# Zero-fill of the shared scratch and y staging buffer in the expert phase, moved between engines and widened

A Trainium2 kernel in raw Bass, reviewed for correctness before it was run.

## The reference

~~~python
import numpy as np
import jax
import jax.numpy as jnp
def _softmax(x, axis=-1):
    return jax.nn.softmax(x, axis=axis)
def _gelu(x):
    return jax.nn.gelu(x, approximate=True)
def _silu(x):
    return jax.nn.silu(x)
def _sigmoid(x):
    return jax.nn.sigmoid(x)
def _layernorm(x, axis=-1, eps=1e-05):
    m = jnp.mean(x, axis=axis, keepdims=True)
    v = jnp.var(x, axis=axis, keepdims=True)
    return (x - m) / jnp.sqrt(v + eps)
def _scatter_add(tgt, idx, src, axis=0):
    return tgt.at[idx].add(src)
def _segment_sum(src, seg, n):
    return jax.ops.segment_sum(src, seg, n)
kernel_name = 'mk_early_fusion_embed_d1_tok_img512_r4_51fb14'
def setup_inputs(seed: int=0):
    np.random.seed(seed)
    _w = jnp.asarray
    def _rec_inputs():
        import jax
        import jax.numpy as jnp
        _rk = jax.random.key(seed)
        x = -0.000121822 + 0.999869 * jax.random.normal(jax.random.fold_in(_rk, 1), (64, 3, 196, 196), jnp.float32)
        x_txt = jax.random.randint(jax.random.fold_in(_rk, 51), (64, 32), 0, 64, jnp.int32)
        return (x, x_txt)
    x, x_txt = _rec_inputs()
    def _L0_tok_setup():
        import jax, jax.numpy as jnp
        import numpy as np
        B, C, H, N_P, HID = (64, 3, 196, 14, 128)
        P = H // N_P
        IN_DIM = C * P * P
        SEQ = N_P * N_P + 1
        def sinusoidal_position(length, d):
            pos = jnp.arange(length, dtype=jnp.float32)[:, None]
            i = jnp.arange(d)[None, :]
            angle = pos / jnp.power(10000.0, (2 * (i // 2)).astype(jnp.float32) / d)
            return jnp.where(i % 2 == 0, jnp.sin(angle), jnp.cos(angle)).astype(jnp.float32)
        key = jax.random.key(seed)
        k_img, k_w, k_b, k_tok = jax.random.split(key, 4)
        img = jax.random.normal(k_img, (B, C, H, H), dtype=jnp.float32)
        W = jax.random.normal(k_w, (HID, IN_DIM), dtype=jnp.float32) / np.sqrt(IN_DIM)
        b = jax.random.normal(k_b, (HID,), dtype=jnp.float32) * 0.01
        token = jax.random.uniform(k_tok, (1, HID), dtype=jnp.float32)
        pos = sinusoidal_position(SEQ, HID)
        return {'img': img, 'W': W, 'b': b, 'token': token, 'pos': pos}
    _L0_tok_all = _L0_tok_setup()
    _L0_tok_in = {k: v for k, v in _L0_tok_all.items() if k in ('W', 'b', 'token', 'pos')}
    del _L0_tok_all
    def _L0_txt_setup():
        import jax, jax.numpy as jnp
        import numpy as np
        HASH_VOCAB = 25000
        BASE = 257
        NGRAM_SIZES = (2, 3, 4)
        def _ngram_hash(tokens, n, vocab):
            B, S = tokens.shape
            padded = jnp.pad(tokens, ((0, 0), (n - 1, 0)))
            h = jnp.zeros((B, S), dtype=jnp.int32)
            for i in range(n):
                p = pow(BASE, n - 1 - i, vocab)
                h = h + padded[:, i:i + S] * jnp.int32(p)
            return h % vocab
        key = jax.random.key(seed)
        k1, k2, k3, k4 = jax.random.split(key, 4)
        tokens = jax.random.randint(k1, (8, 1024), 0, 64, dtype=jnp.int32)
        emb2 = jax.random.normal(k2, (HASH_VOCAB, 128), dtype=jnp.float32)
        emb3 = jax.random.normal(k3, (HASH_VOCAB, 128), dtype=jnp.float32)
        emb4 = jax.random.normal(k4, (HASH_VOCAB, 128), dtype=jnp.float32)
        return {'tokens': tokens, 'emb2': emb2, 'emb3': emb3, 'emb4': emb4}
    _L0_txt_all = _L0_txt_setup()
    _L0_txt_in = {k: v for k, v in _L0_txt_all.items() if k in ('emb2', 'emb3', 'emb4')}
    del _L0_txt_all
    def _L0_attn_setup():
        import math
        import jax, jax.numpy as jnp
        import numpy as np
        B, N, D = (32, 256, 128)
        E, S = (256, 128)
        key = jax.random.key(seed)
        ks = jax.random.split(key, 6)
        x = jax.random.normal(ks[0], (B, N, D), dtype=jnp.float32)
        w = jax.random.uniform(ks[1], (2 * N - 1,), dtype=jnp.float32)
        limit = math.sqrt(6.0 / (D + 2 * E + S))
        uv_w = jax.random.uniform(ks[2], (D, 2 * E + S), minval=-limit, maxval=limit, dtype=jnp.float32)
        o_w = jax.random.normal(ks[3], (E, D), dtype=jnp.float32) * 0.02
        gamma = jax.random.uniform(ks[4], (2, S), dtype=jnp.float32)
        beta = jax.random.uniform(ks[5], (2, S), dtype=jnp.float32)
        g = jnp.asarray(math.sqrt(D), dtype=jnp.float32)
        res_scale = jnp.ones((D,), dtype=jnp.float32)
        return {'x': x, 'w': w, 'uv_w': uv_w, 'o_w': o_w, 'gamma': gamma, 'beta': beta, 'g': g, 'res_scale': res_scale}
    _L0_attn_all = _L0_attn_setup()
    _L0_attn_in = {k: v for k, v in _L0_attn_all.items() if k in ('w', 'uv_w', 'o_w', 'gamma', 'beta', 'g', 'res_scale')}
    del _L0_attn_all
    def _L0_ffn_setup():
        import jax, jax.numpy as jnp
        import numpy as np
        B, S, D, F, E, NS, K = (2, 512, 128, 512, 8, 2, 2)
        key = jax.random.key(seed)
        ks = jax.random.split(key, 6)
        scale = 0.02
        def p(k, shape):
            return jax.random.normal(k, shape, jnp.float32) * scale
        return {'x': jax.random.normal(ks[0], (B, S, D), jnp.float32), 'gate_w': p(ks[1], (E, D)), 'gate_b': jnp.zeros((E,), jnp.float32), 'sw1': p(ks[2], (NS, F, D)), 'sb1': jnp.zeros((NS, F), jnp.float32), 'sw2': p(ks[3], (NS, D, F)), 'sb2': jnp.zeros((NS, D), jnp.float32), 'rw1': p(ks[4], (E, F, D)), 'rb1': jnp.zeros((E, F), jnp.float32), 'rw2': p(ks[5], (E, D, F)), 'rb2': jnp.zeros((E, D), jnp.float32)}
    _L0_ffn_all = _L0_ffn_setup()
    _L0_ffn_in = {k: v for k, v in _L0_ffn_all.items() if k in ('gate_w', 'gate_b', 'sw1', 'sb1', 'sw2', 'sb2', 'rw1', 'rb1', 'rw2', 'rb2')}
    del _L0_ffn_all
    return {'x': x, 'x_txt': x_txt, 'L0_tok_W': _L0_tok_in['W'], 'L0_tok_b': _L0_tok_in['b'], 'L0_tok_token': _L0_tok_in['token'], 'L0_tok_pos': _L0_tok_in['pos'], 'L0_txt_emb2': _L0_txt_in['emb2'], 'L0_txt_emb3': _L0_txt_in['emb3'], 'L0_txt_emb4': _L0_txt_in['emb4'], 'L0_attn_w': _L0_attn_in['w'], 'L0_attn_uv_w': _L0_attn_in['uv_w'], 'L0_attn_o_w': _L0_attn_in['o_w'], 'L0_attn_gamma': _L0_attn_in['gamma'], 'L0_attn_beta': _L0_attn_in['beta'], 'L0_attn_g': _L0_attn_in['g'], 'L0_attn_res_scale': _L0_attn_in['res_scale'], 'L0_ffn_gate_w': _L0_ffn_in['gate_w'], 'L0_ffn_gate_b': _L0_ffn_in['gate_b'], 'L0_ffn_sw1': _L0_ffn_in['sw1'], 'L0_ffn_sb1': _L0_ffn_in['sb1'], 'L0_ffn_sw2': _L0_ffn_in['sw2'], 'L0_ffn_sb2': _L0_ffn_in['sb2'], 'L0_ffn_rw1': _L0_ffn_in['rw1'], 'L0_ffn_rb1': _L0_ffn_in['rb1'], 'L0_ffn_rw2': _L0_ffn_in['rw2'], 'L0_ffn_rb2': _L0_ffn_in['rb2']}
def reference(x, x_txt, L0_tok_W, L0_tok_b, L0_tok_token, L0_tok_pos, L0_txt_emb2, L0_txt_emb3, L0_txt_emb4, L0_attn_w, L0_attn_uv_w, L0_attn_o_w, L0_attn_gamma, L0_attn_beta, L0_attn_g, L0_attn_res_scale, L0_ffn_gate_w, L0_ffn_gate_b, L0_ffn_sw1, L0_ffn_sb1, L0_ffn_sw2, L0_ffn_sb2, L0_ffn_rw1, L0_ffn_rb1, L0_ffn_rw2, L0_ffn_rb2):
    import jax
    import jax.numpy as jnp
    def _L0_tok_ref(img, W, b, token, pos):
        import jax, jax.numpy as jnp
        import numpy as np
        B, C, H, N_P, HID = (64, 3, 196, 14, 128)
        P = H // N_P
        IN_DIM = C * P * P
        SEQ = N_P * N_P + 1
        def sinusoidal_position(length, d):
            pos = jnp.arange(length, dtype=jnp.float32)[:, None]
            i = jnp.arange(d)[None, :]
            angle = pos / jnp.power(10000.0, (2 * (i // 2)).astype(jnp.float32) / d)
            return jnp.where(i % 2 == 0, jnp.sin(angle), jnp.cos(angle)).astype(jnp.float32)
        Bn = img.shape[0]
        patches = img.reshape(Bn, C, N_P, P, N_P, P)
        patches = patches.transpose(0, 2, 4, 1, 3, 5).reshape(Bn, N_P * N_P, IN_DIM)
        tokens = jnp.einsum('bsd,hd->bsh', patches, W) + b
        cls = jnp.broadcast_to(token[None, :, :], (Bn, 1, HID))
        out = jnp.concatenate([cls, tokens], axis=1) + pos
        return out
    def _L0_txt_ref(tokens, emb2, emb3, emb4):
        import jax, jax.numpy as jnp
        import numpy as np
        HASH_VOCAB = 25000
        BASE = 257
        NGRAM_SIZES = (2, 3, 4)
        def _ngram_hash(tokens, n, vocab):
            B, S = tokens.shape
            padded = jnp.pad(tokens, ((0, 0), (n - 1, 0)))
            h = jnp.zeros((B, S), dtype=jnp.int32)
            for i in range(n):
                p = pow(BASE, n - 1 - i, vocab)
                h = h + padded[:, i:i + S] * jnp.int32(p)
            return h % vocab
        tables = {2: emb2, 3: emb3, 4: emb4}
        total = None
        for n in NGRAM_SIZES:
            idx = _ngram_hash(tokens, n, HASH_VOCAB)
            e = tables[n][idx]
            total = e if total is None else total + e
        return total
    def _L0_attn_ref(x, w, uv_w, o_w, gamma, beta, g, res_scale):
        import math
        import jax, jax.numpy as jnp
        import numpy as np
        B, N, D = (32, 256, 128)
        E, S = (256, 128)
        eps = 1e-05
        sqrt_s = math.sqrt(S)
        n = x.shape[1]
        norm = jnp.maximum(jnp.linalg.norm(x, axis=-1, keepdims=True), eps)
        xn = x / norm * g
        uv = jax.nn.silu(xn @ uv_w)
        u, v, base = (uv[..., :E], uv[..., E:2 * E], uv[..., 2 * E:])
        qk_base = base[:, :, None, :] * gamma + beta
        q, k = (qk_base[:, :, 0, :], qk_base[:, :, 1, :])
        qk = jnp.einsum('bms,bns->bmn', q, k)
        i = jnp.arange(n)
        idx = n - 1 + i[None, :] - i[:, None]
        qk = qk + w[idx][None, :, :]
        kernel = jnp.square(jax.nn.relu(qk / sqrt_s))
        out = u * jnp.einsum('bmn,bne->bme', kernel, v)
        out = out @ o_w
        return x * res_scale + out
    def _L0_ffn_ref(x, gate_w, gate_b, sw1, sb1, sw2, sb2, rw1, rb1, rw2, rb2):
        import jax, jax.numpy as jnp
        import numpy as np
        B, S, D, F, E, NS, K = (2, 512, 128, 512, 8, 2, 2)
        b, s, d = x.shape
        t = x.reshape(-1, d)
        T = t.shape[0]
        hs = jax.nn.gelu(jnp.einsum('td,nfd->ntf', t, sw1) + sb1[:, None, :], approximate=False)
        shared = jnp.einsum('ntf,ndf->td', hs, sw2) + sb2.sum(axis=0)
        logits = t @ gate_w.T + gate_b
        probs = jax.nn.softmax(logits, axis=-1)
        top_v, top_i = jax.lax.top_k(probs, K)
        cw = jnp.zeros_like(probs).at[jnp.arange(T)[:, None], top_i].add(top_v)
        hr = jax.nn.gelu(jnp.einsum('td,efd->etf', t, rw1) + rb1[:, None, :], approximate=False)
        oe = jnp.einsum('etf,edf->etd', hr, rw2) + rb2[:, None, :]
        routed = jnp.einsum('etd,te->td', oe, cw)
        return (shared + routed).reshape(b, s, d)
    h = _L0_tok_ref(x, L0_tok_W, L0_tok_b, L0_tok_token, L0_tok_pos)
    h = jnp.concatenate([h, _L0_txt_ref(x_txt, L0_txt_emb2, L0_txt_emb3, L0_txt_emb4)], axis=1)
    h = h + _L0_attn_ref(_layernorm(h, axis=-1), L0_attn_w, L0_attn_uv_w, L0_attn_o_w, L0_attn_gamma, L0_attn_beta, L0_attn_g, L0_attn_res_scale)
    h = h + _L0_ffn_ref(_layernorm(h, axis=-1), L0_ffn_gate_w, L0_ffn_gate_b, L0_ffn_sw1, L0_ffn_sb1, L0_ffn_sw2, L0_ffn_sb2, L0_ffn_rw1, L0_ffn_rb1, L0_ffn_rw2, L0_ffn_rb2)
    return h
_drawn_inputs = setup_inputs
def setup_inputs(seed=0):
    import zlib
    import numpy as np
    out = dict(_drawn_inputs(seed))
    spreads = {'L0_attn_res_scale': (1.0, 0.6),
     'L0_ffn_gate_b': (0.0, 0.8),
     'L0_ffn_sb1': (0.0, 0.8),
     'L0_ffn_sb2': (0.0, 2.0),
     'L0_ffn_rb1': (0.0, 2.0),
     'L0_ffn_rb2': (0.0, 2.0)}
    factors = {'L0_tok_b': 2.802,
     'L0_attn_w': 22.361,
     'L0_ffn_gate_w': 8.0,
     'L0_ffn_sw1': 8.0,
     'L0_ffn_sw2': 8.0,
     'L0_ffn_rw1': 8.0,
     'L0_ffn_rw2': 8.0}
    for name, (base, spread) in spreads.items():
        noise = np.random.default_rng([zlib.crc32(name.encode()), seed]).standard_normal(out[name].shape)
        drawn = base * np.exp(spread * noise) if base else spread * noise
        out[name] = jnp.asarray(drawn.astype(out[name].dtype))
    for name, factor in factors.items():
        out[name] = (out[name] * factor).astype(out[name].dtype)
    return out
~~~

## The kernel before

This version read memory that it had not written, or went out of bounds:

~~~text
RuntimeError: Attempt to read data for sbuf tensor scratch (id: 97) accessed memory that's potentially conflicting with
  - xin (line 102, 
~~~

Parts that the change does not touch are left out, as marked.

~~~python
from contextlib import ExitStack
import numpy as np
import concourse.bass as bass
from concourse import mybir
FP32 = mybir.dt.float32
FP16 = mybir.dt.float16
I32 = mybir.dt.int32
U32 = mybir.dt.uint32
ALU = mybir.AluOpType
ACT = mybir.ActivationFunctionType
AXX = mybir.AxisListType.X
P = 128
IMGS, CHANNELS, SIDE, GRID = 64, 3, 196, 14
PATCHES = GRID * GRID
PATCH_DIM = CHANNELS * (SIDE // GRID) ** 2
TEXT = 32
SEQ = 1 + PATCHES + TEXT
CHUNKS = ((0, 117), (117, 112))
assert CHUNKS[1][0] + CHUNKS[1][1] == SEQ
PAIRS = IMGS // 2
PAIR_SEQ = 2 * SEQ
PAIR_PATCHES = 2 * PATCHES
NCH = 2 * IMGS
KP, KN = 126, 4
KREST = PATCH_DIM - KP * KN
HID = 128
E_GAU = 256
VOCAB, BASE = 25000, 257
EXPERTS, SHARED, F = 8, 2, 512
NF = F // P
ALL_EXPERTS = EXPERTS + SHARED
WCOLS = 2 * ALL_EXPERTS * F
WBLOCK = WCOLS // PAIRS
W2_AT = ALL_EXPERTS * F
TOKENS = IMGS * SEQ
TILE = 256
TILE_CH = TILE // P
TILES = (2 * TOKENS + EXPERTS * (TILE - 1)) // TILE
WORDS = -(-TILES // 4)
B2_LO = 32
EARLY_PAIRS = 18
LATE_PAIRS = PAIRS - EARLY_PAIRS
LOGITS_AT = PAIR_PATCHES
ROW = HID + 2
REGION = TOKENS + TILE
ROW_BUFS = 4
GROUP = 2 * len(CHUNKS) * 2
GROUPS = PAIRS // 2
SPARE = EXPERTS * REGION
SLOT_ROWS = SPARE + TILE
SHARED_B2 = EXPERTS * HID
UNUSED = float(1 << 20)
EPS = 1e-5
TINY = 1e-30
# ... lines 55 to 69 left out
def build(nc, xmain, xrest, tokw_main, tokw_rest, txt, tokb, token, pos, emb2, emb3, emb4,
          w_rel, uv_w, o_w, gamma, beta, g, res, gate_w, gate_b, ffn_w, ffn_b1, shared_b2, routed_b2, out):
    x2t_dram = nc.dram_tensor("x2t_dram", [PAIRS, P, PAIR_SEQ], FP32).ap()
    x2r_dram = nc.dram_tensor("x2r_dram", [PAIRS, P, 4, ROW], FP32).ap()
    slots_dram = nc.dram_tensor("slots_dram", [SLOT_ROWS, ROW], FP32).ap()
    y_dram = nc.dram_tensor("y_dram", [2 * TOKENS, HID], FP32).ap()
    with ExitStack() as keep:
        def sbuf(name, shape, dt=FP32):
            return keep.enter_context(nc.sbuf_tensor(name, shape, dt))
        bank = [keep.enter_context(nc.psum_tensor(f"bank{b}", [P, 512], FP32)) for b in range(8)]
# ... lines 80 to 95 left out
def embed_and_attend(nc, bank, acc, w_hi, w_lo, b1, ident, top8, slot_2nd, tag_2nd, region_at, next_at,
# ... lines 97 to 99 left out
    with ExitStack() as ctx:
        def sb(name, shape, dt=FP32):
            return ctx.enter_context(nc.sbuf_tensor(name, shape, dt))
        def sem(name):
            return ctx.enter_context(nc.semaphore(name))
# ... lines 105 to 206 left out
        N_W = 10
# ... lines 208 to 866 left out
class SharedExperts:
    NG = SHARED * NF
    NJ = NG // 2
    def __init__(self, nc, ctx, tag, first, flip, bank, acc, w_hi, w_lo, b1, b2, ones, x_cols, gel, hid, x2t_dram):
        def sem(name):
            return ctx.enter_context(nc.semaphore(f"{name}_{tag}"))
# ... lines 873 to 942 left out
def experts_and_combine(nc, bank, acc, w_hi, w_lo, b1, ident, top8, slot_2nd, tag_2nd, region_at, next_at,
                        shared_b2, routed_b2,
                        x2t_dram, x2r_dram, slots_dram, y_dram, out):
    LAG, AHEAD = 2, 2
    ROWS_BUFS, TILE_BUFS, Y_BUFS = 4, 8, 5
    assert TILES <= NCH
    with ExitStack() as ctx:
        def sb(name, shape, dt=FP32):
            return ctx.enter_context(nc.sbuf_tensor(name, shape, dt))
        def sem(name):
            return ctx.enter_context(nc.semaphore(name))
# ... lines 954 to 956 left out
        tile_no = sb("tile_no", [P, TILES])
        fill = sb("fill", [P, TILE_CH, ROW])
        totals = sb("totals", [P, EXPERTS])
        zeros = sb("zeros", [P, EXPERTS])
        weight_1st = sb("weight_1st", [P, NCH])
        tiles_i = sb("tiles_i", [P, EXPERTS], I32)
        tiles_f = sb("tiles_f", [P, EXPERTS])
        ends = sb("ends", [P, EXPERTS])
        jump = sb("jump", [P, EXPERTS])
        fill_at = sb("fill_at", [P, EXPERTS], I32)
        tile_e = sb("tile_e", [P, 2 + 4 * WORDS])
        word_f = sb("word_f", [P, WORDS])
        experts_word = sb("experts_word", [P, WORDS], I32)
        base_f = sb("base_f", [P, TILES])
        tile_base = sb("tile_base", [P, TILES], I32)
        scratch = sb("scratch", [P, Y_BUFS * 1024])
        expd = scratch[:, 0:1024].rearrange("p (c e) -> p c e", e=8)
        place = scratch[:, 1024:2048].rearrange("p (c e) -> p c e", e=EXPERTS)
        picked = scratch[:, 2048:3072].rearrange("p (c e) -> p c e", e=EXPERTS)
        y = scratch[:, :].rearrange("p (b i c w) -> p b i c w", b=Y_BUFS, i=2, c=2)
        rows_s = sb("rows_s", [P, ROWS_BUFS, 4, ROW])
        x_cols = sb("x_cols", [P, 2, 2, PAIR_SEQ], FP16)
        gel_all = sb("gel_all", [P, 2 * NF * TILE])
        hid_all = sb("hid_all", [P, 2 * 2 * SharedExperts.NG * PAIR_SEQ], FP16)
        gel_s = gel_all[:, 0:4 * PAIR_SEQ].rearrange("p (j f n) -> p j f n", j=2, f=2)
        hid_s = hid_all[:, :].rearrange("p (s h f n) -> p s h f n", s=2, h=2, n=PAIR_SEQ)
        gel = gel_all[:, :].rearrange("p (s f n) -> p s f n", s=2, f=NF)
        hid = hid_all[:, 0:4 * 2 * NF * TILE].rearrange("p (s h f n) -> p s h f n", s=4, h=2, f=NF)
        rows_all = sb("rows_r", [P, TILE_BUFS * TILE_CH * ROW])
        rows = rows_all[:, :].rearrange("p (b c w) -> p b c w", b=TILE_BUFS, c=TILE_CH)
        B2_COLS = (EXPERTS + SHARED) * HID
        b2_in = rows_all[0:2 * B2_LO, 0:B2_COLS]
        b2_high = rows_all[0:2 * B2_LO, B2_COLS:B2_COLS + (EXPERTS + 1) * HID // 2].bitcast(FP16)
        xT = sb("xT_r", [P, 4, 2, TILE], FP16)
        y_sb = sb("y_sb", [P, 4, TILE_CH, HID])
        y_row = sb("y_row", [P, 4, TILE_CH], U32)
        tr_bank = [b[:, :].bitcast(FP16) for b in (bank[6], bank[7])]
        up_bank, down_bank = (bank[0:2], bank[2:4]), bank[4:6]
        set_up, own_s = sem("set_up"), sem("own_s")
        b2_zeroed, b2_loaded, b2_own, b2_cast = sem("b2_zeroed"), sem("b2_loaded"), sem("b2_own"), sem("b2_cast")
        centred, exps, tags_up, weighed, tables_up = sem("centred"), sem("exps"), sem("tags_up"), sem("weighed"), sem("tables_up")
        scratch_up, scaled, filled = sem("scratch_up"), sem("scaled"), sem("filled")
        rows_in = [sem(f"rows_in{n}") for n in range(ROWS_BUFS)]
        scattered = [sem(f"scattered{n}") for n in range(ROWS_BUFS)]
        tagged = sem("tagged")
        fill_out = sem("fill_out")
        ident_up = sem("ident_up")
        tile_in = [sem(f"tile_in{n}") for n in range(TILE_BUFS)]
        x_tr, x_ready, up_done, down_done = sem("x_tr"), sem("x_ready"), sem("rup_done"), sem("rdown_done")
        gel_ready, hid_hi, hid_ready = sem("rgel_ready"), sem("rhid_hi"), sem("rhid_ready")
        y_ready, row_set = sem("y_ready"), sem("row_set")
        y_out = [sem(f"y_out{n}") for n in range(4)]
        y_in = [sem(f"y_in{n}") for n in range(Y_BUFS)]
        summed, added, stored = sem("summed"), sem("added"), sem("stored")
        early = SharedExperts(nc, ctx, "a", 0, 0, bank, acc, w_hi, w_lo, b1, b2, ones, x_cols, gel_s, hid_s, x2t_dram)
        late = SharedExperts(nc, ctx, "b", EARLY_PAIRS, 1, bank, acc, w_hi, w_lo, b1, b2, ones, x_cols, gel_s, hid_s,
                             x2t_dram)
        NG, NJ = SharedExperts.NG, SharedExperts.NJ
        N_SET = 3
        B2_STEPS = 5
        block = ctx.enter_context(nc.Block())
        y_v = y_dram.rearrange("(b i s k) d -> b s i (k d)", i=2, s=SEQ, k=2)
        out_v = out.rearrange("(b i) s d -> b s i d", i=2)
        def spread(ap, n):
            return ap.rearrange("p (o e) -> p o e", o=1).to_broadcast([P, n, EXPERTS])
        def repeat(ap, n):
            return ap.rearrange("p (c o) -> p c o", o=1).to_broadcast([P, n, EXPERTS])
        def reaches(t, n):
            return not (isinstance(t, int) and t < n)
        def combined(k):
            per = PAIRS / LATE_PAIRS
            return range(int(per * k), PAIRS - 1 if k == LATE_PAIRS - 1 else int(per * (k + 1)))
        def uses(n, bufs, total):
            return len(range(n, total, bufs))
        class Experts:
            def __init__(self, eng):
                self.eng = eng
            def load(self, j):
                self.word = self.eng.value_load(experts_word[0:1, bass.ds(j, 1)], min_val=0, max_val=EXPERTS ** 6 - 1)
                self.known = {}
            def of(self, n):
                if n not in self.known:
                    self.known[n] = self.eng.snap((self.word >> (3 * (n + 2))) & (EXPERTS - 1), min_val=0,
                                                  max_val=EXPERTS - 1)
                return self.known[n]
        def tiles(eng, step):
            whole = TILES // 4 // 2 * 2 - 1
            for t in range(4):
                step(t, t, 0)
            with eng.Fori(0, (whole - 1) // 2) as j:
                for n in range(8):
                    step(8 * j + 4 + n, (4 + n) % 8, 2 * j + 1 + n // 4)
            for t in range(4 * whole, TILES):
                step(t, t % 8, t // 4)
        @block.sync
        def _(sp):
            def load_rows(i):
                b = i % ROWS_BUFS
                if i >= ROWS_BUFS:
                    sp.wait_ge(scattered[b], 64 * (i // ROWS_BUFS))
                sp.dma_start(rows_s[:, b], x2r_dram[i]).then_inc(rows_in[b], 16)
            def fill_tail(e):
                at = sp.value_load(fill_at[0:1, e:e + 1], min_val=0, max_val=SPARE)
                sp.dma_start(slots_dram[bass.ds(at, TILE), :].rearrange("(c p) w -> p c w", p=P),
                             fill[:, :, :]).then_inc(fill_out, 16)
            def load_tile(t):
                b = t % TILE_BUFS
                at = sp.value_load(tile_base[0:1, t:t + 1], min_val=0, max_val=SPARE)
                if t >= TILE_BUFS:
                    sp.wait_ge(x_tr, t - TILE_BUFS + 1)
                    sp.wait_ge(row_set, t - TILE_BUFS + 1)
                    sp.wait_ge(y_ready, t - TILE_BUFS + 1)
                sp.dma_start(rows[:, b], slots_dram[bass.ds(at, TILE), :].rearrange("(c p) w -> p c w", p=P)
                             ).then_inc(tile_in[b], 16)
            def load_y(i):
                b = i % Y_BUFS
                if i == 0:
                    sp.wait_ge(scratch_up, 1)
                for c, (at, n) in enumerate(CHUNKS):
                    sp.dma_start(y[0:n, b, :, c], y_v[i, at:at + n]).then_inc(y_in[b], 16)
            def store(i):
                sp.wait_ge(added, i + 1)
                for c, (at, n) in enumerate(CHUNKS):
                    sp.dma_start(out_v[i, at:at + n], acc[0:n, 4 * i:4 * i + 4, :].rearrange("p (i c) d -> p i c d", c=2)[:, :, c, :]
                                 ).then_inc(stored, 16)
            early.load(sp, 0, 0)
            early.load(sp, 1, 1)
            sp.wait_ge(filled, 2)
            sp.dma_start(slots_dram[SPARE:SPARE + TILE, :].rearrange("(c p) w -> p c w", p=P),
                         fill[:, :, :]).then_inc(fill_out, 16)
            sp.wait_ge(b2_zeroed, 1)
            for row in (0, B2_LO):
                sp.dma_start(b2_in[row:row + 1, EXPERTS * HID:], shared_b2.rearrange("o s d -> o (s d)")).then_inc(b2_loaded, 16)
                sp.dma_start(b2_in[row:row + 1, 0:EXPERTS * HID], routed_b2[0:1, :]).then_inc(b2_loaded, 16)
            for i in range(PAIRS):
                load_rows(i)
                if i == 6:
                    sp.wait_ge(tables_up, 3)
                    for e in range(EXPERTS):
                        fill_tail(e)
            sp.wait_ge(early.up_done, NG * EARLY_PAIRS)
            late.load(sp, 0, 0)
            late.load(sp, 1, 1)
            sp.wait_ge(fill_out, 16 * (EXPERTS + 1))
            for b in range(ROWS_BUFS):
                sp.wait_ge(scattered[b], 64 * uses(b, ROWS_BUFS, PAIRS))
            sp.wait_ge(b2_cast, 2)
            for t in range(TILES):
                load_tile(t)
            for s in range(4):
                sp.wait_ge(y_out[s], 16 * TILE_CH * uses(s, 4, TILES))
            for i in range(Y_BUFS):
                load_y(i)
            for i in range(PAIRS):
                store(i)
                if i + Y_BUFS < PAIRS:
                    load_y(i + Y_BUFS)
            sp.wait_ge(stored, 32 * PAIRS)
        @block.gpsimd
        def _(pool):
            pool.memset(fill[:, :, :], 0.0).then_inc(filled, 1)
            pool.wait_ge(filled, 1)
            pool.memset(fill[:, :, HID:HID + 1], UNUSED).then_inc(filled, 1)
            pool.memset(ones[:, :], 1.0).then_inc(set_up, 1)
            pool.iota(tile_no[:, :], pattern=[[1, TILES]], base=0, channel_multiplier=0,
                      allow_small_or_imprecise_dtypes=True).then_inc(set_up, 1)
            pool.memset(zeros[:, :], 0.0).then_inc(set_up, 1)
            pool.memset(b2_in[:, :], 0.0).then_inc(b2_zeroed, 1)
            own = Own(pool, b2_own)
            own.did(pool.memset(b2[:, :], 0.0))
            pool.wait_ge(b2_loaded, 64)
            s0, s1 = EXPERTS * HID, (EXPERTS + 1) * HID
            own.did(pool.tensor_tensor(b2_in[:, s0:s1], b2_in[:, s0:s1], b2_in[:, s1:], ALU.add))
            own.wait()
            own.did(pool.tensor_copy(b2[0:B2_LO, s0:s1], b2_in[0:B2_LO, s0:s1]))
            own.did(pool.tensor_copy(b2_high[B2_LO:, s0:s1], b2_in[B2_LO:, s0:s1]))
            own.wait()
            own.did(pool.tensor_tensor(b2[B2_LO:2 * B2_LO, s0:s1], b2_in[B2_LO:, s0:s1], b2_high[B2_LO:, s0:s1], ALU.subtract))
            own.wait()
            assert own.n == B2_STEPS
            pool.memset(scratch[:, 3 * 1024:], 0.0).then_inc(scratch_up, 1)
            for j in range(NJ):
                early.low_on_pool(pool, j)
            def scatter_rows(i):
                b = i % ROWS_BUFS
                pool.wait_ge(tagged, i + 1)
                for c in range(4):
                    m = CHUNKS[c % 2][1]
                    pool.indirect_dma_start(
                        out=slots_dram, in_=rows_s[0:m, b, c, :], in_offset=None,
                        out_offset=bass.IndirectOffsetOnAxis(ap=slot_2nd[0:m, 4 * i + c:4 * i + c + 1], axis=0)
                    ).then_inc(scattered[b], 16)
            def scatter_y(t):
                s = t % 4
                pool.wait_ge(row_set, t + 1)
                pool.wait_ge(y_ready, t + 1)
                for c in range(TILE_CH):
                    pool.indirect_dma_start(
                        out=y_dram, in_=y_sb[:, s, c, :], in_offset=None,
                        out_offset=bass.IndirectOffsetOnAxis(ap=y_row[:, s, c:c + 1], axis=0),
                        bounds_check=2 * TOKENS - 1, oob_is_err=False).then_inc(y_out[s], 16)
            def sum_y(i):
                b = i % Y_BUFS
                pool.wait_ge(y_in[b], 32 * (i // Y_BUFS + 1))
                both_y = y[:, b].rearrange("p i c w -> p (i c) w")
                pool.tensor_tensor(both_y[:, :, 0:HID], both_y[:, :, 0:HID], both_y[:, :, HID:], ALU.add).then_inc(summed, 1)
            for i in range(PAIRS):
                scatter_rows(i)
            for t in range(TILES):
                scatter_y(t)
            for i in range(PAIRS):
                sum_y(i)
        @block.scalar
        def _(act):
            act.activation(identh[:, :], ident[:, :], ACT.Copy).then_inc(ident_up, 1)
            act.wait_ge(centred, 1)
            act.activation(expd, expd, ACT.Exp).then_inc(exps, 1)
            for f in range(NG):
                early.gelu(act, 0, f)
                if f % 2 == 1:
                    early.high_on_act(act, f // 2)
            early.load(act, 2, 0)
            def tag_rows(i, b):
                act.wait_ge(rows_in[b], 4 * (i - b) + 16)
                act.activation(rows_s[:, b, :, HID:], tag_2nd[:, bass.ds(4 * i, 4), :], ACT.Copy).then_inc(tagged, 1)
            def pair(i, q):
                for f in range(NG):
                    early.gelu(act, i, f)
                    if f == 2:
                        tag_rows(2 * i, 2 * q % ROWS_BUFS)
                    if f == 6:
                        tag_rows(2 * i + 1, (2 * q + 1) % ROWS_BUFS)
                if not (isinstance(i, int) and i + 2 >= EARLY_PAIRS):
                    early.load(act, i + 2, q % 2)
            act.wait_ge(tags_up, 1)
            tag_rows(0, 0)
            tag_rows(1, 1)
            for i in range(1, EARLY_PAIRS):
                if 2 * i + 1 < PAIRS:
                    pair(i, i)
                else:
                    for f in range(NG):
                        early.gelu(act, i, f)
                    if i + 2 < EARLY_PAIRS:
                        early.load(act, i + 2, i % 2)
            def columns(t, s8):
                act.wait_ge(x_tr, t + 1)
                if reaches(t, 4):
                    act.wait_ge(up_done, 2 * (t - 3))
                act.activation(xT[:, s8 % 4].rearrange("p h n -> p (h n)"),
                               tr_bank[s8 % 2][:, 0:2 * TILE], ACT.Copy).then_inc(x_ready, 1)
            def gelu(t, s8, e, half):
                act.wait_ge(up_done, 2 * t + half + 1)
                if reaches(t, 2):
                    act.wait_ge(hid_ready, t - 1)
                for f in (2 * half, 2 * half + 1):
                    act.activation(gel[:, s8 % 2, f, :], up_bank[s8 % 2][half][:, (f % 2) * TILE:(f % 2 + 1) * TILE],
                                   ACT.Gelu, bias=b1[:, bass.ds((e + SHARED) * NF + f, 1)]).then_inc(gel_ready, 1)
            def step(t, s8, four):
                if s8 % 4 == 0:
                    experts.load(four)
                e = experts.of(s8 % 4)
                gelu(t, s8, e, 0)
                gelu(t, s8, e, 1)
                if not (isinstance(t, int) and t + AHEAD >= TILES):
                    columns(t + AHEAD, (s8 + AHEAD) % 8)
            experts = Experts(act)
            act.wait_ge(tables_up, 3)
            for t in range(AHEAD):
                columns(t, t)
            act.wait_ge(early.hid_ready, NJ * EARLY_PAIRS)
            tiles(act, step)
            act.wait_ge(hid_ready, TILES)
            def scale_y(i):
                act.wait_ge(summed, i + 1)
                for c in range(4):
                    part = y[:, i % Y_BUFS, c // 2, c % 2, 0:HID]
                    last = act.activation(part, part, ACT.Copy, scale=weight_1st[:, 4 * i + c:4 * i + c + 1])
                last.then_inc(scaled, 1)
            for k in range(LATE_PAIRS):
                for f in range(NG):
                    late.gelu(act, k, f)
                    if f % 4 == 3:
                        for i in combined(k)[f // 4::2]:
                            scale_y(i)
                if k + 2 < LATE_PAIRS:
                    late.load(act, k + 2, k % 2)
            scale_y(PAIRS - 1)
        @block.vector
        def _(dve):
            own = Own(dve, own_s)
            def after(instruction):
                own.did(instruction)
                own.wait()
            dve.tensor_tensor(expd, top8[:, :, :], top8[:, :, 0:1].to_broadcast([P, NCH, 8]),
                              ALU.subtract).then_inc(centred, 1)
            dve.wait_ge(set_up, N_SET)
            dve.tensor_tensor(totals[:, :], next_at[:, :], region_at[:, :], ALU.subtract).then_inc(own_s, 1)
            own.n += 1
            dve.wait_ge(exps, 1)
            dve.tensor_copy(tag_2nd[:, :, 1], expd[:, :, 1]).then_inc(tags_up, 1)
            after(dve.reduce_sum(weight_1st[:, :], expd, axis=AXX))
            dve.reciprocal(weight_1st[:, :], weight_1st[:, :]).then_inc(weighed, 1)
            def pair(i, parity):
                for j in range(NJ):
                    early.split(dve, i, parity, j)
                    if j == 2:
                        early.accumulate(dve, i - 1, 0)
                early.accumulate(dve, i - 1, 1)
            dve.wait_ge(early.hid_ready, NJ)
            pair(1, 1)
            after(dve.tensor_scalar(tiles_i[:, :], totals[:, :], float(TILE - 1), None, ALU.add))
            after(dve.tensor_scalar(tiles_i[:, :], tiles_i[:, :], TILE.bit_length() - 1, None, ALU.arith_shift_right))
            after(dve.tensor_copy(tiles_f[:, :], tiles_i[:, :]))
            own.did(dve.tensor_scalar(jump[:, :], tiles_f[:, :], -float(TILE), float(REGION), ALU.mult, ALU.add))
            after(dve.tensor_tensor_scan(ends[:, :], tiles_f[:, :], zeros[:, :], 0.0, ALU.add, ALU.add))
            dve.tensor_tensor(fill_at[:, :], totals[:, :], region_at[:, :], ALU.add).then_inc(tables_up, 1)
            past = picked[:, 0:TILES, :]
            own.did(dve.memset(tile_e[:, :], 0.0))
            after(dve.tensor_tensor(past, repeat(tile_no[:, :], TILES), spread(ends[:, :], TILES), ALU.is_ge))
            own.did(dve.tensor_tensor(place[:, 0:TILES, :], past, spread(jump[:, :], TILES), ALU.mult))
            after(dve.reduce_sum(tile_e[:, 2:2 + TILES], past, axis=AXX))
            after(dve.reduce_sum(base_f[:, :], place[:, 0:TILES, :], axis=AXX))
            own.did(dve.tensor_scalar(tile_e[:, 2:2 + TILES], tile_e[:, 2:2 + TILES], float(EXPERTS - 1), None, ALU.min))
            after(dve.scalar_tensor_tensor(out=base_f[:, :], in0=tile_no[:, :], scalar=float(TILE), in1=base_f[:, :],
                                           op0=ALU.mult, op1=ALU.add))
            dve.tensor_scalar(tile_base[:, :], base_f[:, :], float(SPARE), None, ALU.min).then_inc(tables_up, 1)
            after(dve.tensor_copy(word_f[:, :], tile_e[:, 0:4 * WORDS:4]))
            for n in range(1, 6):
                after(dve.scalar_tensor_tensor(out=word_f[:, :], in0=tile_e[:, n:n + 4 * WORDS - 3:4], scalar=float(EXPERTS ** n),
                                               in1=word_f[:, :], op0=ALU.mult, op1=ALU.add))
            dve.tensor_copy(experts_word[:, :], word_f[:, :]).then_inc(tables_up, 1)
            dve.wait_ge(b2_own, B2_STEPS)
            s0 = EXPERTS * HID
            own.did(dve.tensor_copy(b2_high[B2_LO:, 0:s0], b2_in[B2_LO:, 0:s0]))
            dve.tensor_copy(b2[0:B2_LO, 0:s0], b2_in[0:B2_LO, 0:s0]).then_inc(b2_cast, 1)
            own.wait()
            dve.tensor_tensor(b2[B2_LO:2 * B2_LO, 0:s0], b2_in[B2_LO:, 0:s0], b2_high[B2_LO:, 0:s0],
                              ALU.subtract).then_inc(b2_cast, 1)
            pair_loop(dve, pair, 2, EARLY_PAIRS)
            early.accumulate(dve, EARLY_PAIRS - 1, 0)
            early.accumulate(dve, EARLY_PAIRS - 1, 1)
            def y_rows(t, s8):
                dve.wait_ge(tile_in[s8], 2 * (t - s8) + 16)
                if reaches(t, 4):
                    dve.wait_ge(y_out[s8 % 4], 4 * TILE_CH * (t - s8 % 4))
                dve.tensor_copy(y_row[:, s8 % 4, :], rows[:, s8, :, HID]).then_inc(row_set, 1)
            def split(t, s8):
                s = s8 % 4
                dve.wait_ge(gel_ready, NF * t + NF)
                if reaches(t, 4):
                    dve.wait_ge(down_done, t - 3)
                else:
                    dve.wait_ge(early.down_done, 2 * EARLY_PAIRS - (2 if t < 3 else 0))
                dve.tensor_copy(hid[:, s, 0], gel[:, s8 % 2]).then_inc(hid_hi, 1)
                dve.wait_ge(hid_hi, t + 1)
                dve.tensor_tensor(hid[:, s, 1], gel[:, s8 % 2], hid[:, s, 0], ALU.subtract).then_inc(hid_ready, 1)
            def out_y(t, s8):
                s = s8 % 4
                dve.wait_ge(down_done, t + 1)
                if reaches(t, 4):
                    dve.wait_ge(y_out[s], 4 * TILE_CH * (t - s))
                for c in range(TILE_CH):
                    last = dve.tensor_scalar(y_sb[:, s, c, :], down_bank[s8 % 2][:, c * HID:(c + 1) * HID],
                                             rows[:, s8, c, HID + 1:HID + 2], None, ALU.mult)
                last.then_inc(y_ready, 1)
            def step(t, s8, four):
                split(t, s8)
                y_rows(t, s8)
                if reaches(t, LAG):
                    out_y(t - LAG, (s8 - LAG) % 8)
            tiles(dve, step)
            for t in range(TILES - LAG, TILES):
                out_y(t, t % 8)
            def add_y(i):
                dve.wait_ge(scaled, i + 1)
                if i >= EARLY_PAIRS:
                    dve.wait_ge(late.acc_done, 2 * (i - EARLY_PAIRS) + 2)
                part = acc[:, 4 * i:4 * i + 4, :]
                dve.tensor_tensor(part, part, y[:, i % Y_BUFS].rearrange("p i c w -> p (i c) w")[:, :, 0:HID],
                                  ALU.add).then_inc(added, 1)
            dve.wait_ge(down_done, TILES - 2)
            for k in range(LATE_PAIRS):
                for j in range(NJ):
                    if k == 1 and j == 0:
                        dve.wait_ge(down_done, TILES)
                    late.split(dve, k, k % 2, j)
                    if k > 0 and j == 2:
                        late.accumulate(dve, k - 1, 0)
                if k > 0:
                    late.accumulate(dve, k - 1, 1)
                for i in combined(k):
                    add_y(i)
            for img in range(2):
                late.accumulate(dve, LATE_PAIRS - 1, img)
            add_y(PAIRS - 1)
        @block.tensor
        def _(pe):
            for f in range(4):
                early.up(pe, 0, 0, f)
            early.up(pe, 0, 0, 4)
            early.up(pe, 0, 0, 5)
            early.up(pe, 0, 0, 6)
            early.up(pe, 0, 0, 7)
            def pair(i, parity):
                for f in range(NG):
                    early.up(pe, i, parity, f)
                    if f % 2 == 1:
                        early.down(pe, i - 1, 1 - parity, f // 2)
            pe.wait_ge(b2_own, B2_STEPS)
            pe.wait_ge(set_up, N_SET)
            pair(1, 1)
            pair_loop(pe, pair, 2, EARLY_PAIRS)
            def transposes(t, s8):
                pe.wait_ge(tile_in[s8], 2 * (t - s8) + 16)
                if reaches(t, 2):
                    pe.wait_ge(x_ready, t - 1)
                for h in range(2):
                    for c in range(TILE_CH):
                        x16 = rows[:, s8, c, h * HID // 2:(h + 1) * HID // 2].bitcast(FP16)
                        last = pe.transpose(tr_bank[s8 % 2][:, h * TILE + c * P:h * TILE + (c + 1) * P], x16, identh[:, :])
                last.then_inc(x_tr, 1)
            def up(t, s8, e, f):
                if f == 0:
                    pe.wait_ge(x_ready, t + 1)
                if f % 2 == 0 and reaches(t, 2):
                    pe.wait_ge(gel_ready, NF * (t - 2) + f + 2)
                dst = up_bank[s8 % 2][f // 2][:, (f % 2) * TILE:(f % 2 + 1) * TILE]
                w1 = bass.ds((e + SHARED) * F, F)
                hi = w_hi[:, w1][:, f * P:(f + 1) * P]
                lo = w_lo[:, w1][:, f * P:(f + 1) * P]
                pe.matmul(dst, hi, xT[:, s8 % 4, 0, :], start=True, stop=False)
                pe.matmul(dst, hi, xT[:, s8 % 4, 1, :], start=False, stop=False)
                last = pe.matmul(dst, lo, xT[:, s8 % 4, 0, :], start=False, stop=True)
                if f % 2 == 1:
                    last.then_inc(up_done, 1)
            def down(t, s8, e):
                s = s8 % 4
                pe.wait_ge(hid_ready, t + 1)
                if reaches(t, 2):
                    pe.wait_ge(y_ready, t - 1)
                dsts = [down_bank[s8 % 2][:, c * HID:(c + 1) * HID] for c in range(TILE_CH)]
                for c, dst in enumerate(dsts):
                    pe.matmul(dst, ones[:, :], b2[:, bass.ds(e * HID, HID)], start=True, stop=False)
                    for f in range(NF):
                        w2 = bass.ds(W2_AT + (e + SHARED) * F, F)
                        w2_hi, w2_lo = w_hi[:, w2][:, f * P:(f + 1) * P], w_lo[:, w2][:, f * P:(f + 1) * P]
                        h_hi, h_lo = hid[:, s, 0, f, c * P:(c + 1) * P], hid[:, s, 1, f, c * P:(c + 1) * P]
                        pe.matmul(dst, h_hi, w2_hi, start=False, stop=False)
                        pe.matmul(dst, h_hi, w2_lo, start=False, stop=False)
                        last = pe.matmul(dst, h_lo, w2_hi, start=False, stop=f == NF - 1)
                last.then_inc(down_done, 1)
            experts = Experts(pe)
            def step(t, s8, four):
                s = s8 % 4
                if s == 0:
                    experts.load(four)
                e = experts.of(s)
                up(t, s8, e, 0)
                up(t, s8, e, 1)
                if not (isinstance(t, int) and t + AHEAD >= TILES):
                    transposes(t + AHEAD, (s8 + AHEAD) % 8)
                up(t, s8, e, 2)
                up(t, s8, e, 3)
                if reaches(t, LAG):
                    down(t - LAG, (s8 - LAG) % 8, experts.of(s - LAG))
            pe.wait_ge(ident_up, 1)
            pe.wait_ge(tables_up, 3)
            pe.wait_ge(b2_cast, 2)
            for c in range(4):
                early.down(pe, EARLY_PAIRS - 1, 1, c)
            for t in range(AHEAD):
                transposes(t, t)
            pe.wait_ge(early.gel_ready, NG * EARLY_PAIRS)
            pe.wait_ge(early.acc_done, 2 * EARLY_PAIRS)
            tiles(pe, step)
            down(TILES - 2, (TILES - 2) % 8, experts.of((TILES - 2) % 4))
            pe.wait_ge(gel_ready, NF * TILES)
            for f in range(4):
                late.up(pe, 0, 0, f)
            down(TILES - 1, (TILES - 1) % 8, experts.of((TILES - 1) % 4))
            for f in range(4, NG):
                late.up(pe, 0, 0, f)
            pe.wait_ge(y_ready, TILES)
            for k in range(1, LATE_PAIRS):
                for f in range(NG):
                    late.up(pe, k, k % 2, f)
                    if f % 2 == 1:
                        late.down(pe, k - 1, (k - 1) % 2, f // 2)
            for c in range(4):
                late.down(pe, LATE_PAIRS - 1, (LATE_PAIRS - 1) % 2, c)
def layouts(x, x_txt, L0_tok_W, L0_tok_b, L0_tok_token, L0_tok_pos, L0_txt_emb2, L0_txt_emb3,
# ... lines 1449 to 1488 left out
def kernel(**inputs):
# ... lines 1490 to 1493 left out
    args = [nc.dram_tensor(f"in_{name}", a.shape, mybir.dt.from_np(a.dtype), kind="ExternalInput").ap()
            for name, a in arrays.items()]
    out = nc.dram_tensor("out", (IMGS, SEQ, HID), FP32, kind="ExternalOutput").ap()
# ... lines 1497 to 1500 left out
~~~

## The change

The y staging buffers are views of `scratch`, whose first three blocks serve earlier as `expd`, `place` and `picked`. The y loads fill only 117 or 112 partitions, and the tables write only the first `TILES` of `NCH` columns, so some padding was read without ever being written. The change zeroes everything past `expd` on the Vector engine before the tables are built. A wait on `scratch_up` then orders the table writes after the fill, and the GpSimd fill of the last two blocks goes away.

~~~diff
--- before.py
+++ after.py
@@ -1133,9 +1133,8 @@
             own.wait()
             own.did(pool.tensor_tensor(b2[B2_LO:2 * B2_LO, s0:s1], b2_in[B2_LO:, s0:s1], b2_high[B2_LO:, s0:s1], ALU.subtract))
             own.wait()
             assert own.n == B2_STEPS
-            pool.memset(scratch[:, 3 * 1024:], 0.0).then_inc(scratch_up, 1)
             for j in range(NJ):
                 early.low_on_pool(pool, j)
             def scatter_rows(i):
                 b = i % ROWS_BUFS
@@ -1256,16 +1255,18 @@
             dve.wait_ge(exps, 1)
             dve.tensor_copy(tag_2nd[:, :, 1], expd[:, :, 1]).then_inc(tags_up, 1)
             after(dve.reduce_sum(weight_1st[:, :], expd, axis=AXX))
             dve.reciprocal(weight_1st[:, :], weight_1st[:, :]).then_inc(weighed, 1)
+            dve.memset(scratch[:, 1024:], 0.0).then_inc(scratch_up, 1)
             def pair(i, parity):
                 for j in range(NJ):
                     early.split(dve, i, parity, j)
                     if j == 2:
                         early.accumulate(dve, i - 1, 0)
                 early.accumulate(dve, i - 1, 1)
             dve.wait_ge(early.hid_ready, NJ)
             pair(1, 1)
+            dve.wait_ge(scratch_up, 1)
             after(dve.tensor_scalar(tiles_i[:, :], totals[:, :], float(TILE - 1), None, ALU.add))
             after(dve.tensor_scalar(tiles_i[:, :], tiles_i[:, :], TILE.bit_length() - 1, None, ALU.arith_shift_right))
             after(dve.tensor_copy(tiles_f[:, :], tiles_i[:, :]))
             own.did(dve.tensor_scalar(jump[:, :], tiles_f[:, :], -float(TILE), float(REGION), ALU.mult, ALU.add))
~~~

## The check

The check is the build for the chip, then a run in the instruction-level simulator with its race detector on. The run must end, and the outputs must be finite and agree with the reference within bounds. The ways it can end:

A. it passes
B. a data race: two accesses to the same memory (SBUF, PSUM or DRAM) that nothing orders, a PSUM bank conflict among them
C. a semaphore race: a wait that different increments can meet, or an increment or clear that is not ordered with a wait and can change what the wait sees
D. deadlock or hang: instructions wait on each other for ever, whether the build finds the cycle, the simulator stops, or the run times out
E. NaN or inf turns up in an output or on the way
F. wrong values: finite, but they differ from the reference by more than the check allows
G. a read of memory that was never written or still holds another tile's data, or an access out of bounds
H. the build refuses the kernel: no space, an operand or instruction that the hardware rules do not allow, or a check of the builder such as low-precision accumulation
I. the chip stops the program with an error

## The review, before the run

**Coverage of scratch.** TOKENS = 14656, so TILES = 31352 // 256 = 122. `place` and `picked` therefore write 976 of their 1024 columns, leaving 2000:2048 and 3024:3072 unwritten. `sum_y` reads all 128 partitions of `y[:, b]`, while `load_y` writes only `y[0:n, ...]` with n = 117 or 112. That explains the earlier error, at b = 1. Now `dve.memset(scratch[:, 1024:], 0.0)` covers blocks 1 to 4, and `expd` covers all of block 0 (128 × 8 columns). This is closed.

**Order of the new fill.** The memset is disjoint from `expd`, which ACT and DVE use. The same-engine write-after-write against `past` and `place` is covered by `dve.wait_ge(scratch_up, 1)`. `scratch_up` has one increment and two waits at 1. SP's wait precedes `load_y(0)` and so every later load. SP also passes `tables_up` 3 and all `y_out` totals first, so the table reads are over. No cycle is added, because the memset waits for nothing new. Pool goes straight from `own.wait()` to `low_on_pool`, and B2_STEPS is still 5.

**Padding numerics.** Padding rows hold zeros, exponentials or table values of at most about 15k. They are scaled by a weight that should be at most 1 over about seven rounds, and they are never stored. They stay finite. `add_y` also reads all partitions of `acc`, whose initialisation is not shown.

**y ring.** `y_in[b]` takes 32 per round and the wait is `32 * (i // Y_BUFS + 1)`. `load_y(i + 5)` follows `store(i)`, which waits `added` at i + 1. The counts agree, provided `added` i + 1 really means that every user of buffer i has finished.

**Order of scaling (least trusted).** The earlier run stopped around `sum_y(1)`, so the combine loop past the first pairs is newly reached. LATE_PAIRS is 14 and `per` = 32/14 = 2.286. The boundaries of `combined(k)` are 0, 2, 4, 6, 9, 11, 13, 16, 18, 20, 22, 25, 27, 29, so k = 3, 6 and 10 hold three pairs.

ACT walks `combined(k)[f // 4::2]` at f = 3 and f = 7. For k = 3 it scales 6 and 8 at f = 3, then 7 at f = 7. `scaled` counts completions, so the eighth increment comes from `scale_y(8)` and the ninth from `scale_y(7)`.

DVE runs `add_y` in order 6, 7, 8, and `add_y(7)` waits `scaled` at 8. Pair 8's increment meets that wait, so it says nothing about pair 7. ACT's in-place write of `y[:, 2]` and DVE's read of it are then unordered.

The other waits before that point do not help. `late.split(3, j=3)` should need gelu f = 7, which ACT issues before `scale_y(7)`. `late.accumulate(2, 1)` depends on PE work for pair 2. `late.acc_done` applies only from pair 18. `load_y(12)`, which reuses buffer 2 after `added` 8, inherits the same gap.

In time DVE probably arrives late. Four short activations take about 1.2 µs, while DVE first does a split, an accumulate and `add_y(6)`. The values may therefore be right, and only a detector that follows the increment order would object. The pattern repeats for pairs 13 to 15 and 22 to 24.

**Rest of the combine.** For late pairs, `combined(13)` ends at 30, which needs accumulate(12), and that is done just before. Pair 31 comes after the last accumulate. Nothing deadlocks in the odd order: `scale_y(8)` needs `load_y(8)`, which needs `added` 4, reached at k = 1.

**Build.** The memset is fp32 in SBUF on 4096 columns, with no space or operand concern.

Chances: A 0.38, B 0.47, C 0.03, D 0.02, E 0.01, F 0.03, G 0.05, H 0.005, I 0.005.

Forecast: B.

## The result

The version failed with a data race.

~~~text
RaceCondition: Single-core race (core 0)
READ(scratch) without proper synchronization with prior op WRITE(scratch) which is Activation instruction #1597, but this READ is only synchronized with Activation instructions through #1596.
Prior Instruction I-12583 : ACT Activation wait:S[summed]>=8 out=[dt.float32@scratch_set+2048:[[5120, 128], [1, 128]]] in=[dt.float32@scratch_set+2048:[[5120, 128], [1, 128]], 0, dt.float32@weight_1st_set+28:[[128, 128], [1, 1]], 0] func=ActivationFunctionType.Copy 
Current Instruction I-13536 : DVE TensorTensor wait:S[scaled]>=8 out=[dt.float32@acc_set+3584:[[16384, 128], [1, 512]]] in=[dt.float32@acc_set+3584:[[16384, 128], [1, 512]], dt.float32@scratch_set+2048:[[5120, 128], [256, 4], [1, 128]]] op=AluOpType.add  update:S[added]++1
~~~

## The repair

A later version passed the same check. Against the failing version:

~~~diff
--- before.py
+++ after.py
@@ -1230,19 +1230,20 @@
                 act.wait_ge(summed, i + 1)
                 for c in range(4):
                     part = y[:, i % Y_BUFS, c // 2, c % 2, 0:HID]
                     last = act.activation(part, part, ACT.Copy, scale=weight_1st[:, 4 * i + c:4 * i + c + 1])
                 last.then_inc(scaled, 1)
             for k in range(LATE_PAIRS):
                 for f in range(NG):
                     late.gelu(act, k, f)
                     if f % 4 == 3:
-                        for i in combined(k)[f // 4::2]:
+                        due = combined(k)
+                        for i in due[:len(due) // 2] if f == 3 else due[len(due) // 2:]:
                             scale_y(i)
                 if k + 2 < LATE_PAIRS:
                     late.load(act, k + 2, k % 2)
             scale_y(PAIRS - 1)
         @block.vector
         def _(dve):
             own = Own(dve, own_s)
             def after(instruction):
                 own.did(instruction)
~~~

## Why

**The fault.** It is in the combine phase, in lines the change did not touch. `add_y(i)` waits `dve.wait_ge(scaled, i + 1)`. That wait means "pair i is scaled" for every i only if `scale_y` runs in rising pair order. ACT broke the order with `for i in combined(k)[f // 4::2]:`.

NG is `SHARED * NF` = 8, so the branch `if f % 4 == 3` is taken at f = 3 and f = 7. LATE_PAIRS is 14 and `per` = 32/14. `combined(3)` is therefore 6, 7, 8. At f = 3 the slice `[0::2]` gives 6 and 8; at f = 7 the slice `[1::2]` gives 7.

Each `scale_y` increments `scaled` once, on its last activation. Pairs 0 to 5 bring it to 6, `scale_y(6)` to 7, `scale_y(8)` to 8 and `scale_y(7)` to 9. DVE goes through `for i in combined(k): add_y(i)` as 6, 7, 8. `add_y(7)` waits for 8, and pair 8's increment satisfies that wait. Nothing then orders DVE's read of pair 7 after ACT's in-place write of it.

**The message.** It can be counted out to exactly this pair.
- The ACT instruction waits `S[summed]>=8`, which is `act.wait_ge(summed, i + 1)` with i = 7.
- Its scale is at `weight_1st_set+28`, which is 4·7 + 0, so it is the first of the four activations of `scale_y(7)`.
- Its output at `scratch_set+2048` is buffer 7 % 5 = 2 of 1024 columns each.
- The DVE instruction waits `S[scaled]>=8` and writes `acc_set+3584` = 4·7·128, which is `add_y(7)`.

DVE is ordered with ACT only "through #1596", one number before the write. In code order the item just before `scale_y(7)` is `late.gelu(act, k, f)` at f = 7. That fits DVE having followed ACT through the gelu results. The body of `late.split` is left out above, so the identity of #1596 is not settled.

Only the middle pair of a three-pair trip is exposed. `add_y(8)` waits for 9, which `scale_y(7)` supplies after `scale_y(8)` on the same engine. By the same arithmetic pairs 14 (k = 6) and 23 (k = 10) carry the same fault; the message names only pair 7.

**The repair.** The line `for i in due[:len(due) // 2] if f == 3 else due[len(due) // 2:]:` removes the fault. For three pairs it gives 6 at f = 3, then 7 and 8 at f = 7. For two pairs it gives one and one, as before. `scale_y` now rises without gaps from 0 to 30, and `scale_y(PAIRS - 1)` follows. The count i + 1 therefore always means that pair i's activations are done.

This cures the race and does not merely silence the check: the wait in `add_y` now covers the read. It also closes buffer reuse. SP issues `load_y(i + Y_BUFS)` after `store(i)`, which waits on `added`, and `added` now implies that the scaling is finished. `due = combined(k)` only gives the range a name.

**What has nothing to do with it.** The wide `dve.memset(scratch[:, 1024:], 0.0)`, the wait on `scratch_up` and the removed GpSimd fill are untouched by the repair and stand in the passing version. With them the earlier refusal did not appear again, and the run got as far as the combine loop.

**Not settled.** The earlier message is cut off, so the read that stopped that run is not pinned. No output of the failing version is shown, so it is unknown whether its values would have been right.

## On a chip

It could do harm: the architecture page of the Trainium skill says engines run in parallel, ordered only by semaphores, and here the count can be met before pair 7 is scaled. By the code, DVE could then add unscaled or partly scaled y rows, and `load_y(12)` could refill the buffer under a late `scale_y(7)`. DVE has other work before `add_y(7)` and may usually arrive late enough; no chip run is shown.

## The review in hindsight

The review named the fault exactly and forecast B. The step that decided it was writing out `combined(3)` against the slice `[f // 4::2]`: "the eighth increment comes from `scale_y(8)` and the ninth from `scale_y(7)`", set beside `add_y(7)` waiting for 8. It then closed the remaining way out by noting that DVE's other dependence on ACT, through gelu f = 7, ends just before `scale_y(7)`. The message, with its "through #1596", agrees with that.

One statement goes further than the text allows: "The earlier run stopped around `sum_y(1)`". The printed message is cut off and names no pair. The inference from the unwritten columns of `place` is sound, but it should have been worded as an inference. The reading of the fault did not depend on it.

## What to carry to other kernels

Where each item adds one to a semaphore, a wait for i + 1 shows that item i is done, for every i, only if the producer finishes items in the order in which the consumer counts them. Where a producer splits its items by a stride, write out the longest trip: with a stride of 2, two items hide a reordering that three expose. When a change removes an early stop, review the code behind that stop as if it were new, because the stopped run did not test it.
